# A change to a kernel

A Trainium2 kernel in raw Bass. Each change is traced through the code before it is run; then its result is given, and at the end why.

## The inputs

The reference program's inputs, by name, type and shape:

~~~text
x: float32 [16, 256, 2048]
ctx_1024: float32 [16, 256, 512]
g_xattn: float32 [1]
g_ffn: float32 [1]
L0_xattn_Wq: float32 [256, 256]
L0_xattn_Wk: float32 [256, 256]
L0_xattn_Wv: float32 [256, 256]
L0_xattn_Wskip: float32 [256, 256]
L0_ffn_lora_A: float32 [8, 16, 2048]
L0_ffn_lora_B: float32 [8, 2048, 16]
L0_ffn_W: float32 [2048, 2048]
L0_ffn_bias: float32 [2048]
L0_ffn_lora_weights: float32 [8]
~~~

## The kernel

This version passes the check below. Parts that the changes do not touch are left out, as marked.

~~~python
from contextlib import ExitStack
import concourse.bass as bass
from concourse import mybir
F32 = mybir.dt.float32
F16 = mybir.dt.float16
U32 = mybir.dt.uint32
ALU = mybir.AluOpType
ACT = mybir.ActivationFunctionType
AX = mybir.AxisListType
RMAX = bass.bass_isa.ReduceOp.max
P = 128
EXPONENT = 0x7F800000
TINY = 1e-30
EPS = 1e-5
U_EXP = 10
P_EXP = 14
IN_EXP = 6
GV_EXP = -7
W_EXP = 14
LORA_SCALE = 2.0
def flamingo_kernel(nc, x, ctx_in, g_xattn, g_ffn, wq, wk, wv, wskip, lora_a, lora_b, w, bias,
                    lora_weights, out):
    B, C, N = x.shape
    M = ctx_in.shape[2]
    NADAPT, RANK, D = lora_a.shape
    O = w.shape[0]
    CT = C // P
    MT = M // P
    CH = 512
    NQ = N // CH
    TPC = CH // P
    TPB = N // P
    KT = D // P
    OC = O // CH
    ST = B * C // P
    XPB = CT * NQ
    assert CT == 2 and MT == 4 and NQ == 4 and TPC == 4 and NADAPT * RANK == P
    x1_dram = nc.dram_tensor("x1_scratch", [B, C, N], F32, kind="Internal").ap()
# ... lines 39 to 43 left out
    with ExitStack() as outer:
        def sem(name):
            return outer.enter_context(nc.semaphore(name))
        def keep(name, shape, dt):
            return outer.enter_context(nc.sbuf_tensor(name, shape, dt))
        ident = keep("ident", [P, P], F32)
        xring = keep("xring", [P, 4, D], F32)
        u2 = keep("u2", [P, D], F32)
        bt = keep("bt", [P, O], F32)
        biasg = keep("biasg", [P, O], F32)
        tg = keep("tg", [P, 2], F32)
        coef = keep("coef", [P, 1], F32)
        wabs = keep("wabs", [P, O * D // (P * 1024)], F32)
        minus_half = keep("minus_half", [P, 2], F32)
        idle_pool = keep("idle_pool", [P, 1], F32)
        idle_dve = keep("idle_dve", [P, 1], F32)
        a_nat = xring[:, 1, :]
        w_stage = [xring[:, 2 + i, :].rearrange("p (t d) -> p t d", t=4) for i in range(2)]
        b_nat = u2[:, :].rearrange("p (t n r) -> p t n r", n=NADAPT, r=RANK)
        s_ident0 = sem("s_ident0")
        s_ident = sem("s_ident")
        s_lora_in = sem("s_lora_in")
        s_wstage = [sem("s_wstage0"), sem("s_wstage1")]
        def load_w_block(eng, blk):
            oc, db = blk // 4, blk % 4
            src = w[oc * CH:(oc + 1) * CH, db * 512:(db + 1) * 512].rearrange("(t p) d -> p t d", p=P)
            eng.dma_start(w_stage[blk % 2], src).then_inc(s_wstage[blk % 2], 16)
        with ExitStack() as phase:
            def sb(name, shape, dt):
                return phase.enter_context(nc.sbuf_tensor(name, shape, dt))
            def ps(name):
                return phase.enter_context(nc.psum_tensor(name, [P, CH], F32))
# ... lines 76 to 107 left out
            cscale = sb("cscale", [P, 1], F32)
            e_scale = sb("e_scale", [P, 2], F32)
            a_att = sb("a_att", [P, 2], F32)
            nmax = sb("nmax", [P, 4], F32)
            nbias = sb("nbias", [P, 4], F32)
            rsum = sb("rsum", [P, 4], F32)
            rinv = sb("rinv", [P, 4], F32)
# ... lines 115 to 141 left out
            s_scanned = sem("s_scanned")
# ... lines 143 to 153 left out
            s_ctxl = sem("s_ctxl")
            s_gvh = sem("s_gvh")
            s_gv = sem("s_gv")
            s_energy = sem("s_energy")
            s_nmax = sem("s_nmax")
            s_nbias = sem("s_nbias")
            s_exp = sem("s_exp")
# ... lines 161 to 167 left out
            s_gv_ps = sem("s_gv_ps")
# ... lines 169 to 173 left out
            SCANS = O * D // (P * 1024)
            SPB = SCANS // B
            assert SPB == 2
            w_pieces = w.rearrange("o (h d) -> (o h) d", d=1024).rearrange("(n p) d -> n p d", p=P)
            LAG = 7
            def piece(b, par, s, first):
                if first and s < LAG:
                    return None
                q, rest = divmod(s - LAG if s >= LAG else s - LAG + TPB, 2 * CT)
                return (b, par, q, rest // 2, rest % 2) if s >= LAG else (b - 1, 1 - par, q, rest // 2, rest % 2)
            GV = {9: 0, 10: 1, 11: 2, 12: 3}
            def batches(emit, eng):
                emit(0, 0, True, False)
                with eng.Fori(0, (B - 2) // 2) as i:
                    emit(2 * i + 1, 1, False, False)
                    emit(2 * i + 2, 0, False, False)
                emit(B - 1, (B - 1) % 2, False, True)
            with nc.Block() as block:
                @block.sync
                def _(sp):
# ... lines 194 to 197 left out
                    def load_x(b, par, q):
                        sp.dma_start(xb[:, par, :, q * CH:(q + 1) * CH], x_rows[b, :, :, q * CH:(q + 1) * CH]
                                     ).then_inc(s_x_in[par][q], 16)
# ... lines 201 to 209 left out
                        load_x(0, 0, q)
                    sp.dma_start(biasg[:, :], bias.rearrange("(a n) -> a n", a=1).to_broadcast([P, O])
                                 ).then_inc(s_bias_in, 16)
                    sp.dma_start(a_nat, lora_a.rearrange("n r d -> (n r) d")).then_inc(s_lora_in, 16)
                    for n in range(NADAPT):
                        sp.dma_start(coef[n * RANK:(n + 1) * RANK, :],
                                     lora_weights[n:n + 1].rearrange("(a n) -> a n", a=1).to_broadcast([RANK, 1])
                                     ).then_inc(s_lora_in, 16)
                    load_w_block(sp, 0)
                    load_w_block(sp, 1)
                    for n in range(NADAPT):
                        sp.dma_start(b_nat[:, :, n, :], lora_b[n].rearrange("(p t) r -> p t r", p=P)
                                     ).then_inc(s_lora_in, 16)
                    def emit(b, par, first, last):
                        if not last:
                            sp.wait_ge(s_ctxl, b + 1)
# ... lines 226 to 231 left out
                                if not first:
                                    sp.wait_ge(s_x1_stored[q], 16 * CT * b)
                                load_x(b + 1, 1 - par, q)
                        for q in range(2):
                            for ct in range(CT):
                                store_x1(b, par, q, ct, XPB * b + CT * q + ct)
                    batches(emit, sp)
# ... lines 239 to 254 left out
                    def u_low(b, q):
                        for ct in range(CT):
                            pool.wait_ge(s_uh, 8 * b + 2 * q + ct + 1)
                            cols = slice(q * CH, (q + 1) * CH)
                            nc.gpsimd.tensor_tensor(ul[:, ct, cols], u32[:, ct, :], uh[:, ct, cols],
                                                    ALU.subtract).then_inc(s_ul, 1)
# ... lines 261 to 274 left out
                    def emit(b, par, first, last):
                        if not last:
                            ctx_max(b + 1)
                        u_low(b, 2)
                        u_low(b, 3)
                        if not last:
                            rstd_of(b + 1, 1 - par)
                            u_low(b + 1, 0)
                            u_low(b + 1, 1)
                    batches(emit, pool)
                @block.scalar
                def _(act):
                    act.wait_ge(s_gates_in, 32)
                    nc.scalar.activation(tg[:, :], gates[:, :], ACT.Tanh).then_inc(s_tanh, 1)
                    def ctx_high(b):
                        act.wait_ge(s_csc, 4 * b + 4)
# ... lines 291 to 369 left out
                def _(dve):
# ... lines 371 to 385 left out
                    def normalise(b, par, q):
                        if q == 0:
                            dve.wait_ge(s_rstd, b + 1)
                            dve.wait_ge(s_mean, b + 1)
                        for ct in range(CT):
                            n = 8 * b + 2 * q + ct
                            if not (isinstance(n, int) and n < 2):
                                dve.wait_ge(s_ul, n - 1)
                            nc.vector.tensor_scalar(u32[:, ct, :], xb[:, par, ct, q * CH:(q + 1) * CH],
                                                    mean[:, par, ct:ct + 1], rstd[:, par, ct:ct + 1],
                                                    ALU.subtract, ALU.mult).then_inc(s_u32, 1)
# ... lines 397 to 425 left out
                    def gv_low(b, par, k):
                        dve.wait_ge(s_gvh, 4 * b + k + 1)
                        dst, hi = (gl[:, par, k, :], gh[:, par, k, :]) if k < 2 else \
                            (vl[:, par, 2 * k - 4:2 * k - 2, :].rearrange("p t c -> p (t c)"),
                             vh[:, par, 2 * k - 4:2 * k - 2, :].rearrange("p t c -> p (t c)"))
                        nc.vector.scalar_tensor_tensor(out=dst, in0=ps_gv[k][:, :], scalar=2.0 ** GV_EXP, in1=hi,
                                                       op0=ALU.mult, op1=ALU.subtract).then_inc(s_gv, 1)
# ... lines 433 to 442 left out
                    def row_sum(j, s):
                        dve.wait_ge(s_exp, j + 1)
                        nc.vector.reciprocal(rinv[:, s % 4:s % 4 + 1], rsum[:, s % 4:s % 4 + 1]).then_inc(s_rinv, 1)
# ... lines 446 to 508 left out
                    def emit(b, par, first, last):
                        for s in range(TPB):
                            j = TPB * b + s
                            if not last and s - 1 in GV:
                                gv_low(b + 1, 1 - par, GV[s - 1])
                            row_max(b, par, s)
                            if not (first and s < 1):
                                row_sum(j - 1, (s - 1) % TPB)
# ... lines 517 to 541 left out
                                    normalise(b + 1, 1 - par, 0)
                                if s == 14:
                                    normalise(b + 1, 1 - par, 1)
                    STATS = {3: 0, 6: 1, 9: 2, 11: 3}
                    batches(emit, dve)
                    row_sum(TPB * B - 1, TPB - 1)
                    for s in (TPB - 3, TPB - 2, TPB - 1):
                        p_low(TPB * (B - 1) + s, s)
                    add_piece(piece(B - 1, (B - 1) % 2, TPB - 1, False))
                    for s in range(LAG):
                        add_piece(piece(B, B % 2, s, False))
                @block.tensor
                def _(pe):
                    def split_product(dst, terms, finish):
                        ops = [(lo_l if k == 2 else hi_l, lo_r if k == 1 else hi_r)
# ... lines 557 to 605 left out
                    def transpose_p(j, s):
                        pe.wait_ge(s_pn, j + 1)
                        if not (isinstance(j, int) and j < 2):
                            pe.wait_ge(s_ptl, j - 1)
                        for mt in range(MT):
                            ins = nc.tensor.transpose(ps_t[s % 2][:, mt * P:(mt + 1) * P],
                                                      pf[:, s % 4, mt * P:(mt + 1) * P], ident[:, :])
                        ins.then_inc(s_t, 1)
                    def sum_piece(what, first, last):
                        b, par, q, ct, is_att = what
                        n = XPB * b + CT * q + ct
                        cols = slice(q * CH, (q + 1) * CH)
                        rows = slice(ct * P, (ct + 1) * P)
                        k = 2 * ct + is_att
                        if q == 0 and first:
                            pe.wait_ge(s_gv, k + 1)
                        elif q == 1 and not last:
                            pe.wait_ge(s_gv, 4 * (b + 1) + k + 1)
                        else:
                            pe.wait_ge(s_x1 if is_att else s_skip_add, n - 1)
                        if not is_att:
                            split_product(ps_s[ct][:, :],
# ... lines 628 to 637 left out
                    def emit(b, par, first, last):
                        for s in range(TPB):
                            energy(b, par, s, first)
                            if not last and s in GV:
                                k = GV[s]
                                pe.wait_ge(s_x1 if k % 2 else s_skip_add, XPB * b + k // 2 + 1)
                                g_or_v(b + 1, 1 - par, k)
                            if piece(b, par, s, first):
                                sum_piece(piece(b, par, s, first), first, last)
                            if not (first and s < 2):
                                transpose_p(TPB * b + s - 2, (s - 2) % TPB)
                    batches(emit, pe)
                    for s in range(LAG):
                        sum_piece(piece(B, B % 2, s, False), False, False)
                        if s < 2:
                            transpose_p(TPB * B + s - 2, TPB + s - 2)
        with ExitStack() as phase:
            def sb(name, shape, dt):
                return phase.enter_context(nc.sbuf_tensor(name, shape, dt))
            def ps(name):
                return phase.enter_context(nc.psum_tensor(name, [P, CH], F32))
            wh = sb("wh", [P, OC * KT, CH], F16)
            wl = sb("wl", [P, OC * KT, CH], F16)
            u2h = sb("u2h", [P, 2, KT, P], F16)
            u2l = sb("u2l", [P, 2, KT, P], F16)
            fmax = sb("fmax", [P, 3], F32)
            fmaxa = sb("fmaxa", [P, 3], F32)
            fbound = sb("fbound", [P, 2], F32)
            fpow = sb("fpow", [P, 1], F32)
            frec = sb("frec", [P, 1], F32)
            fscale = sb("fscale", [P, 1], F32)
            a_ffn = sb("a_ffn", [P, 1], F32)
            stats2 = sb("stats2", [P, 4, 6], F32)
            mv2 = sb("mv2", [P, 2], F32)
            vare2 = sb("vare2", [P, 1], F32)
            rstd2 = sb("rstd2", [P, 1], F32)
            ps_w = [ps(f"ps_w{i}") for i in range(4)]
            ps_u = [ps("ps_u0"), ps("ps_u1")]
            ps_f = [ps("ps_f0"), ps("ps_f1")]
            s_bt_ps = sem("s_bt_ps")
            s_bt = sem("s_bt")
            s_fmax = sem("s_fmax")
            s_fmaxa = sem("s_fmaxa")
            s_fsc = sem("s_fsc")
            s_unit = sem("s_unit")
            s_wh = sem("s_wh")
            s_wl = sem("s_wl")
# ... lines 685 to 694 left out
            s_u2l = sem("s_u2l")
            s_f = sem("s_f")
            s_out = sem("s_out")
            def row_tiles(emit, eng):
                for r in range(4):
                    emit(r, 0, r, r == 0, False)
                with eng.Fori(1, ST // 4 - 1) as i:
                    for r in range(4):
                        emit(4 * i + r, i, r, False, False)
                for r in range(4):
                    emit(ST - 4 + r, ST // 4 - 1, r, False, r == 3)
            with nc.Block() as block:
                @block.sync
                def _(sp):
                    def load_row(i, r):
                        sp.dma_start(xring[:, r, :], x1_tiles[i, :, :]).then_inc(s_row_in[r], 16)
                    load_row(0, 0)
                    for blk in range(2, 16):
                        sp.wait_ge(s_unit, 4 * (blk - 1))
                        load_w_block(sp, blk)
                    sp.wait_ge(s_unit, OC * KT)
                    load_row(1, 1)
                    load_row(2, 2)
# ... lines 718 to 730 left out
                    row_tiles(emit, sp)
                    sp.wait_ge(s_out_stored, 16 * (ST - 1 + OC))
                @block.gpsimd
                def _(pool):
                    pool.wait_ge(s_fmax, 3)
                    nc.gpsimd.partition_all_reduce(fmaxa[:, :], fmax[:, :], P, RMAX).then_inc(s_fmaxa, 1)
                    def prepare(i, r):
                        pool.wait_ge(s_vare2, i + 1)
                        nc.gpsimd.tensor_tensor(rstd2[:, :], vare2[:, :], minus_half[:, 0:1],
                                                ALU.pow).then_inc(s_rstd2, 1)
                        pool.wait_ge(s_u2, i + 1)
                        nc.gpsimd.tensor_tensor(xring[:, r, :], xring[:, r, :], biasg[:, :],
                                                ALU.add).then_inc(s_xbias, 1)
                    def emit(i, f, r, first, last):
                        if not last:
                            prepare(i + 1, (r + 1) % 4)
                    prepare(0, 0)
                    row_tiles(emit, pool)
                @block.scalar
                def _(act):
                    act.wait_ge(s_fsc, 7)
                    with act.Fori(0, OC) as oc:
                        for kt in range(KT):
                            act.wait_ge(s_unit, KT * oc + kt + 1)
                            nc.scalar.activation(wh[:, bass.ds(KT * oc + kt, 1), :], ps_w[kt % 4][:, None, :],
                                                 ACT.Copy, scale=fscale[:, 0:1]).then_inc(s_wh, 1)
                    def u2_high(i, r):
                        for k in range(4):
                            act.wait_ge(s_ut, 4 * i + k + 1)
                            nc.scalar.activation(u2h[:, r % 2, 4 * k:4 * k + 4, :].rearrange("p t n -> p (t n)"),
                                                 ps_u[k % 2][:, :], ACT.Copy).then_inc(s_u2h, 1)
                    def emit(i, f, r, first, last):
                        if not last:
                            u2_high(i + 1, r + 1)
                    u2_high(0, 0)
                    row_tiles(emit, act)
                @block.vector
                def _(dve):
                    dve.wait_ge(s_lora_in, 16 * (1 + 2 * NADAPT))
                    for g in range(4):
                        dve.wait_ge(s_bt_ps, g + 1)
                        nc.vector.tensor_scalar(
                            bt[:, :].rearrange("q (p t) -> q t p", t=KT)[:, 4 * g:4 * g + 4, :],
                            ps_w[g][:, :].rearrange("q (t p) -> q t p", t=4), coef[:, 0:1], LORA_SCALE,
                            ALU.mult, ALU.mult).then_inc(s_bt, 1)
                    nc.vector.tensor_reduce(fmax[:, 0:1], a_nat, AX.X, ALU.max,
                                            apply_absolute_value=True).then_inc(s_fmax, 1)
                    nc.vector.tensor_reduce(fmax[:, 2:3], wabs[:, :], AX.X, ALU.max).then_inc(s_fmax, 1)
                    dve.wait_ge(s_bt, 4)
                    nc.vector.tensor_reduce(fmax[:, 1:2], bt[:, :], AX.X, ALU.max,
                                            apply_absolute_value=True).then_inc(s_fmax, 1)
                    dve.wait_ge(s_fmaxa, 1)
                    nc.vector.tensor_tensor(fbound[:, 0:1], fmaxa[:, 0:1], fmaxa[:, 1:2], ALU.mult).then_inc(s_fsc, 1)
                    dve.wait_ge(s_fsc, 1)
                    nc.vector.scalar_tensor_tensor(out=fbound[:, 1:2], in0=fbound[:, 0:1], scalar=float(P),
                                                   in1=fmaxa[:, 2:3], op0=ALU.mult, op1=ALU.add).then_inc(s_fsc, 1)
                    dve.wait_ge(s_fsc, 2)
                    nc.vector.tensor_scalar(frec[:, :], fbound[:, 1:2], TINY, None, ALU.max).then_inc(s_fsc, 1)
                    dve.wait_ge(s_fsc, 3)
                    nc.vector.tensor_scalar(fpow[:, :].bitcast(U32), frec[:, :].bitcast(U32), EXPONENT, None,
                                            ALU.bitwise_and).then_inc(s_fsc, 1)
                    dve.wait_ge(s_fsc, 4)
                    nc.vector.reciprocal(frec[:, :], fpow[:, :]).then_inc(s_fsc, 1)
                    nc.vector.tensor_scalar(a_ffn[:, :], fpow[:, :], tg[:, 1:2], 2.0 ** (-U_EXP - W_EXP),
                                            ALU.mult, ALU.mult).then_inc(s_fsc, 1)
                    dve.wait_ge(s_fsc, 6)
                    nc.vector.tensor_scalar(fscale[:, :], frec[:, :], 2.0 ** W_EXP, None, ALU.mult).then_inc(s_fsc, 1)
                    dve.wait_ge(s_fsc, 7)
                    def prepare(i, f, r):
                        dve.wait_ge(s_row_in[r], 16 * (f + 1))
                        for q in range(4):
                            nc.vector.bn_stats(stats2[:, q, :], xring[:, r, q * CH:(q + 1) * CH]).then_inc(s_stats2, 1)
                        dve.wait_ge(s_stats2, 4 * (i + 1))
                        nc.vector.tensor_copy(idle_dve[:, :], minus_half[:, 0:1])
                        nc.vector.bn_aggr(mv2[:, :], stats2[:, :, :].rearrange("p q s -> p (q s)")).then_inc(s_aggr2, 1)
                        dve.wait_ge(s_aggr2, i + 1)
                        nc.vector.tensor_scalar(vare2[:, :], mv2[:, 1:2], EPS, 2.0 ** (-2 * U_EXP),
                                                ALU.add, ALU.mult).then_inc(s_vare2, 1)
                        dve.wait_ge(s_rstd2, i + 1)
                        if not (isinstance(i, int) and i == 0):
                            dve.wait_ge(s_ut, 4 * i)
                        nc.vector.tensor_scalar(u2[:, :], xring[:, r, :], mv2[:, 0:1], rstd2[:, 0:1],
                                                ALU.subtract, ALU.mult).then_inc(s_u2, 1)
                    def u2_low(i, r, ks):
                        for k in ks:
                            dve.wait_ge(s_u2h, 4 * i + k + 1)
                            nc.vector.tensor_tensor(u2l[:, r % 2, 4 * k:4 * k + 4, :].rearrange("p t n -> p (t n)"),
                                                    ps_u[k % 2][:, :],
                                                    u2h[:, r % 2, 4 * k:4 * k + 4, :].rearrange("p t n -> p (t n)"),
                                                    ALU.subtract).then_inc(s_u2l, 1)
                    def finish(i, r, oc):
# ... lines 822 to 824 left out
                        o = xring[:, r, oc * CH:(oc + 1) * CH]
                        nc.vector.scalar_tensor_tensor(out=o, in0=ps_f[oc % 2][:, :], scalar=a_ffn[:, 0:1], in1=o,
                                                       op0=ALU.mult, op1=ALU.add).then_inc(s_out, 1)
                    prepare(0, 0, 0)
                    with dve.Fori(0, OC) as oc:
                        for kt in range(KT):
                            dve.wait_ge(s_wh, KT * oc + kt + 1)
                            n = bass.ds(KT * oc + kt, 1)
                            nc.vector.scalar_tensor_tensor(
                                out=wl[:, n, :], in0=ps_w[kt % 4][:, None, :], scalar=fscale[:, 0:1],
                                in1=wh[:, n, :], op0=ALU.mult, op1=ALU.subtract).then_inc(s_wl, 1)
                    u2_low(0, 0, range(4))
                    def emit(i, f, r, first, last):
                        if not last:
                            prepare(i + 1, f + (1 if r == 3 else 0), (r + 1) % 4)
                        finish(i, r, 0)
                        if not last:
                            u2_low(i + 1, r + 1, (0, 1))
                        finish(i, r, 1)
                        if not last:
                            u2_low(i + 1, r + 1, (2, 3))
                        finish(i, r, 2)
                        finish(i, r, 3)
                    row_tiles(emit, dve)
                @block.tensor
                def _(pe):
                    pe.wait_ge(s_lora_in, 16 * (1 + 2 * NADAPT))
                    for g in range(4):
                        for t in range(4):
                            ins = nc.tensor.transpose(ps_w[g][:, t * P:(t + 1) * P], b_nat[:, 4 * g + t, :, :].rearrange("p n r -> p (n r)"),
                                                      ident[:, :])
                        ins.then_inc(s_bt_ps, 1)
                    pe.wait_ge(s_bt, 4)
                    def unit(oc, kt):
                        if kt % 4 == 0:
                            pe.wait_ge(s_wstage[(kt // 4) % 2], 32 * oc + 16 * (kt // 8 + 1))
                        if not (isinstance(oc, int) and kt < 4):
                            pe.wait_ge(s_wl, KT * oc + kt - 3)
                        for t in range(4):
                            nc.tensor.matmul(ps_w[kt % 4][:, t * P:(t + 1) * P],
                                             w_stage[(kt // 4) % 2][:, t, (kt % 4) * P:(kt % 4 + 1) * P],
                                             ident[:, :], is_transpose=True, start=t == 0, stop=False)
                        nc.tensor.matmul(ps_w[kt % 4][:, :], a_nat[:, kt * P:(kt + 1) * P],
                                         bt[:, bass.ds(CH * oc, CH)], start=False, stop=True).then_inc(s_unit, 1)
                    for kt in range(KT):
                        unit(0, kt)
                    with pe.Fori(1, OC) as oc:
                        for kt in range(KT):
                            unit(oc, kt)
                    def transpose_rows(i, r, k):
                        n = 4 * i + k
                        if k == 0:
                            pe.wait_ge(s_u2, i + 1)
                        if not (isinstance(n, int) and n < 2):
                            pe.wait_ge(s_u2l, n - 1)
                        for t in range(4):
                            ins = nc.tensor.transpose(ps_u[k % 2][:, t * P:(t + 1) * P],
                                                      u2[:, (4 * k + t) * P:(4 * k + t + 1) * P], ident[:, :])
                        ins.then_inc(s_ut, 1)
                    def product(i, r, oc):
# ... lines 885 to 890 left out
                        for kt in range(KT):
# ... lines 892 to 895 left out
                            ins = nc.tensor.matmul(ps_f[oc % 2][:, :], lo, wh[:, n, :], start=False,
                                                   stop=kt == KT - 1)
                        ins.then_inc(s_f, 1)
                    for k in range(4):
                        transpose_rows(0, 0, k)
                    def emit(i, f, r, first, last):
                        product(i, r, 0)
                        if not last:
                            transpose_rows(i + 1, r + 1, 0)
                            transpose_rows(i + 1, r + 1, 1)
                        product(i, r, 1)
                        if not last:
                            transpose_rows(i + 1, r + 1, 2)
                            transpose_rows(i + 1, r + 1, 3)
                        product(i, r, 2)
                        product(i, r, 3)
                    row_tiles(emit, pe)
_INS = ["x", "ctx_1024", "g_xattn", "g_ffn", "L0_xattn_Wq", "L0_xattn_Wk", "L0_xattn_Wv", "L0_xattn_Wskip",
        "L0_ffn_lora_A", "L0_ffn_lora_B", "L0_ffn_W", "L0_ffn_bias", "L0_ffn_lora_weights"]
def kernel(**inputs):
# ... lines 916 to 921 left out
    for name in _INS:
        a = _np.ascontiguousarray(inputs[name])
        arrays[f"in_{name}"] = a
        args.append(nc.dram_tensor(f"in_{name}", a.shape, _mybir.dt.from_np(a.dtype), kind="ExternalInput").ap())
    args.append(nc.dram_tensor("out_0", inputs["x"].shape, _mybir.dt.float32, kind="ExternalOutput").ap())
# ... lines 927 to 930 left out
~~~

## The check

Each version is built for the chip and then run in the instruction-level simulator with its race detector on. The run must end, and the outputs must be finite and agree with the reference within bounds. A version can fail by a data race, a semaphore race, a deadlock, NaN or inf, wrong values, a read of memory that it has not written, or a refusal by the build. The simulator fills memory that was never written with NaN and refuses most reads of bytes that still belong to an earlier tile.

## Change 1, to the kernel above

~~~diff
--- before.py
+++ after.py
@@ -57,17 +57,22 @@
         minus_half = keep("minus_half", [P, 2], F32)
         idle_pool = keep("idle_pool", [P, 1], F32)
         idle_dve = keep("idle_dve", [P, 1], F32)
+        fscale = keep("fscale", [P, 1], F32)
+        a_ffn = keep("a_ffn", [P, 1], F32)
         a_nat = xring[:, 1, :]
-        w_stage = [xring[:, 2 + i, :].rearrange("p (t d) -> p t d", t=4) for i in range(2)]
+        w_stage = [t.rearrange("p (t d) -> p t d", t=4)
+                   for t in (xring[:, 2, :], xring[:, 3, :], xring[:, 0, :], u2[:, :])]
         b_nat = u2[:, :].rearrange("p (t n r) -> p t n r", n=NADAPT, r=RANK)
         s_ident0 = sem("s_ident0")
         s_ident = sem("s_ident")
         s_lora_in = sem("s_lora_in")
-        s_wstage = [sem("s_wstage0"), sem("s_wstage1")]
+        s_wstage = [sem(f"s_wstage{i}") for i in range(4)]
+        def stage_of(blk):
+            return blk % 4 if blk < 12 else blk % 2
         def load_w_block(eng, blk):
             oc, db = blk // 4, blk % 4
             src = w[oc * CH:(oc + 1) * CH, db * 512:(db + 1) * 512].rearrange("(t p) d -> p t d", p=P)
-            eng.dma_start(w_stage[blk % 2], src).then_inc(s_wstage[blk % 2], 16)
+            eng.dma_start(w_stage[stage_of(blk)], src).then_inc(s_wstage[stage_of(blk)], 16)
         with ExitStack() as phase:
             def sb(name, shape, dt):
                 return phase.enter_context(nc.sbuf_tensor(name, shape, dt))
@@ -108,6 +113,11 @@
             cscale = sb("cscale", [P, 1], F32)
             e_scale = sb("e_scale", [P, 2], F32)
             a_att = sb("a_att", [P, 2], F32)
+            fmax = sb("fmax", [P, 3], F32)
+            fmaxa = sb("fmaxa", [P, 3], F32)
+            fbound = sb("fbound", [P, 2], F32)
+            fpow = sb("fpow", [P, 1], F32)
+            frec = sb("frec", [P, 1], F32)
             nmax = sb("nmax", [P, 4], F32)
             nbias = sb("nbias", [P, 4], F32)
             rsum = sb("rsum", [P, 4], F32)
@@ -154,6 +164,9 @@
             s_ctxl = sem("s_ctxl")
             s_gvh = sem("s_gvh")
             s_gv = sem("s_gv")
+            s_fmax = sem("s_fmax")
+            s_fmaxa = sem("s_fmaxa")
+            s_fsc = sem("s_fsc")
             s_energy = sem("s_energy")
             s_nmax = sem("s_nmax")
             s_nbias = sem("s_nbias")
@@ -210,16 +223,18 @@
                         load_x(0, 0, q)
                     sp.dma_start(biasg[:, :], bias.rearrange("(a n) -> a n", a=1).to_broadcast([P, O])
                                  ).then_inc(s_bias_in, 16)
-                    sp.dma_start(a_nat, lora_a.rearrange("n r d -> (n r) d")).then_inc(s_lora_in, 16)
-                    for n in range(NADAPT):
-                        sp.dma_start(coef[n * RANK:(n + 1) * RANK, :],
-                                     lora_weights[n:n + 1].rearrange("(a n) -> a n", a=1).to_broadcast([RANK, 1])
-                                     ).then_inc(s_lora_in, 16)
-                    load_w_block(sp, 0)
-                    load_w_block(sp, 1)
-                    for n in range(NADAPT):
-                        sp.dma_start(b_nat[:, :, n, :], lora_b[n].rearrange("(p t) r -> p t r", p=P)
-                                     ).then_inc(s_lora_in, 16)
+                    def load_ffn_weights():
+                        sp.dma_start(a_nat, lora_a.rearrange("n r d -> (n r) d")).then_inc(s_lora_in, 16)
+                        for n in range(NADAPT):
+                            sp.dma_start(coef[n * RANK:(n + 1) * RANK, :],
+                                         lora_weights[n:n + 1].rearrange("(a n) -> a n", a=1).to_broadcast([RANK, 1])
+                                         ).then_inc(s_lora_in, 16)
+                        load_w_block(sp, 0)
+                        load_w_block(sp, 1)
+                        load_w_block(sp, 2)
+                        for n in range(NADAPT):
+                            sp.dma_start(b_nat[:, :, n, :], lora_b[n].rearrange("(p t) r -> p t r", p=P)
+                                         ).then_inc(s_lora_in, 16)
                     def emit(b, par, first, last):
                         if not last:
                             sp.wait_ge(s_ctxl, b + 1)
@@ -232,6 +247,8 @@
                                 if not first:
                                     sp.wait_ge(s_x1_stored[q], 16 * CT * b)
                                 load_x(b + 1, 1 - par, q)
+                        if first:
+                            load_ffn_weights()
                         for q in range(2):
                             for ct in range(CT):
                                 store_x1(b, par, q, ct, XPB * b + CT * q + ct)
@@ -282,6 +299,8 @@
                             u_low(b + 1, 0)
                             u_low(b + 1, 1)
                     batches(emit, pool)
+                    pool.wait_ge(s_fmax, 3)
+                    nc.gpsimd.partition_all_reduce(fmaxa[:, :], fmax[:, :], P, RMAX).then_inc(s_fmaxa, 1)
                 @block.scalar
                 def _(act):
                     act.wait_ge(s_gates_in, 32)
@@ -509,8 +528,11 @@
                     def emit(b, par, first, last):
                         for s in range(TPB):
                             j = TPB * b + s
-                            if not last and s - 1 in GV:
-                                gv_low(b + 1, 1 - par, GV[s - 1])
+                            if s - 1 in GV:
+                                if last:
+                                    bt_quarter(GV[s - 1])
+                                else:
+                                    gv_low(b + 1, 1 - par, GV[s - 1])
                             row_max(b, par, s)
                             if not (first and s < 1):
                                 row_sum(j - 1, (s - 1) % TPB)
@@ -542,6 +564,34 @@
                                     normalise(b + 1, 1 - par, 0)
                                 if s == 14:
                                     normalise(b + 1, 1 - par, 1)
+                            elif s == 5:
+                                dve.wait_ge(s_lora_in, 16 * (1 + 2 * NADAPT))
+                                max_of_lora(0, a_nat)
+                            elif s == 14:
+                                dve.wait_ge(s_gv, 4 * B + 4)
+                                max_of_lora(1, bt[:, :])
+                            elif s == 15:
+                                dve.wait_ge(s_scanned, SCANS)
+                                nc.vector.tensor_reduce(fmax[:, 2:3], wabs[:, :], AX.X, ALU.max).then_inc(s_fmax, 1)
+                    def bt_quarter(k):
+                        dve.wait_ge(s_gv_ps, 4 * B + k + 1)
+                        nc.vector.tensor_scalar(
+                            bt[:, :].rearrange("q (p t) -> q t p", t=KT)[:, 4 * k:4 * k + 4, :],
+                            ps_gv[k][:, :].rearrange("q (t p) -> q t p", t=4), coef[:, 0:1], LORA_SCALE,
+                            ALU.mult, ALU.mult).then_inc(s_gv, 1)
+                    def max_of_lora(i, t):
+                        nc.vector.tensor_reduce(fmax[:, i:i + 1], t, AX.X, ALU.max,
+                                                apply_absolute_value=True).then_inc(s_fmax, 1)
+                    def ffn_scale():
+                        dve.wait_ge(s_fmaxa, 1)
+                        nc.vector.tensor_tensor(fbound[:, 0:1], fmaxa[:, 0:1], fmaxa[:, 1:2], ALU.mult).then_inc(s_fsc, 1)
+                        dve.wait_ge(s_fsc, 1)
+                        nc.vector.scalar_tensor_tensor(out=fbound[:, 1:2], in0=fbound[:, 0:1], scalar=float(P),
+                                                       in1=fmaxa[:, 2:3], op0=ALU.mult, op1=ALU.add).then_inc(s_fsc, 1)
+                        dve.wait_ge(s_fsc, 2)
+                        power_of_two(fpow[:, :], frec[:, :], fscale[:, :], fbound[:, 1:2], W_EXP, s_fsc, 2)
+                        nc.vector.tensor_scalar(a_ffn[:, :], fpow[:, :], tg[:, 1:2], 2.0 ** (-U_EXP - W_EXP),
+                                                ALU.mult, ALU.mult).then_inc(s_fsc, 1)
                     STATS = {3: 0, 6: 1, 9: 2, 11: 3}
                     batches(emit, dve)
                     row_sum(TPB * B - 1, TPB - 1)
@@ -550,6 +600,8 @@
                     add_piece(piece(B - 1, (B - 1) % 2, TPB - 1, False))
                     for s in range(LAG):
                         add_piece(piece(B, B % 2, s, False))
+                        if s == 2:
+                            ffn_scale()
                 @block.tensor
                 def _(pe):
                     def split_product(dst, terms, finish):
@@ -611,7 +663,15 @@
                             ins = nc.tensor.transpose(ps_t[s % 2][:, mt * P:(mt + 1) * P],
                                                       pf[:, s % 4, mt * P:(mt + 1) * P], ident[:, :])
                         ins.then_inc(s_t, 1)
-                    def sum_piece(what, first, last):
+                    def transpose_lora_b(k):
+                        if k == 0:
+                            pe.wait_ge(s_lora_in, 16 * (1 + 2 * NADAPT))
+                        for t in range(4):
+                            ins = nc.tensor.transpose(ps_gv[k][:, t * P:(t + 1) * P],
+                                                      b_nat[:, 4 * k + t, :, :].rearrange("p n r -> p (n r)"),
+                                                      ident[:, :])
+                        ins.then_inc(s_gv_ps, 1)
+                    def sum_piece(what, first):
                         b, par, q, ct, is_att = what
                         n = XPB * b + CT * q + ct
                         cols = slice(q * CH, (q + 1) * CH)
@@ -619,7 +679,7 @@
                         k = 2 * ct + is_att
                         if q == 0 and first:
                             pe.wait_ge(s_gv, k + 1)
-                        elif q == 1 and not last:
+                        elif q == 1:
                             pe.wait_ge(s_gv, 4 * (b + 1) + k + 1)
                         else:
                             pe.wait_ge(s_x1 if is_att else s_skip_add, n - 1)
@@ -638,17 +698,20 @@
                     def emit(b, par, first, last):
                         for s in range(TPB):
                             energy(b, par, s, first)
-                            if not last and s in GV:
+                            if s in GV:
                                 k = GV[s]
                                 pe.wait_ge(s_x1 if k % 2 else s_skip_add, XPB * b + k // 2 + 1)
-                                g_or_v(b + 1, 1 - par, k)
+                                if last:
+                                    transpose_lora_b(k)
+                                else:
+                                    g_or_v(b + 1, 1 - par, k)
                             if piece(b, par, s, first):
-                                sum_piece(piece(b, par, s, first), first, last)
+                                sum_piece(piece(b, par, s, first), first)
                             if not (first and s < 2):
                                 transpose_p(TPB * b + s - 2, (s - 2) % TPB)
                     batches(emit, pe)
                     for s in range(LAG):
-                        sum_piece(piece(B, B % 2, s, False), False, False)
+                        sum_piece(piece(B, B % 2, s, False), False)
                         if s < 2:
                             transpose_p(TPB * B + s - 2, TPB + s - 2)
         with ExitStack() as phase:
@@ -660,13 +723,6 @@
             wl = sb("wl", [P, OC * KT, CH], F16)
             u2h = sb("u2h", [P, 2, KT, P], F16)
             u2l = sb("u2l", [P, 2, KT, P], F16)
-            fmax = sb("fmax", [P, 3], F32)
-            fmaxa = sb("fmaxa", [P, 3], F32)
-            fbound = sb("fbound", [P, 2], F32)
-            fpow = sb("fpow", [P, 1], F32)
-            frec = sb("frec", [P, 1], F32)
-            fscale = sb("fscale", [P, 1], F32)
-            a_ffn = sb("a_ffn", [P, 1], F32)
             stats2 = sb("stats2", [P, 4, 6], F32)
             mv2 = sb("mv2", [P, 2], F32)
             vare2 = sb("vare2", [P, 1], F32)
@@ -674,11 +730,6 @@
             ps_w = [ps(f"ps_w{i}") for i in range(4)]
             ps_u = [ps("ps_u0"), ps("ps_u1")]
             ps_f = [ps("ps_f0"), ps("ps_f1")]
-            s_bt_ps = sem("s_bt_ps")
-            s_bt = sem("s_bt")
-            s_fmax = sem("s_fmax")
-            s_fmaxa = sem("s_fmaxa")
-            s_fsc = sem("s_fsc")
             s_unit = sem("s_unit")
             s_wh = sem("s_wh")
             s_wl = sem("s_wl")
@@ -695,6 +746,7 @@
             s_u2l = sem("s_u2l")
             s_f = sem("s_f")
             s_out = sem("s_out")
+            ROWS_AT = {6: 0, 8: 1, 11: 2, 14: 3}
             def row_tiles(emit, eng):
                 for r in range(4):
                     emit(r, 0, r, r == 0, False)
@@ -708,9 +760,12 @@
                 def _(sp):
                     def load_row(i, r):
                         sp.dma_start(xring[:, r, :], x1_tiles[i, :, :]).then_inc(s_row_in[r], 16)
-                    load_row(0, 0)
-                    for blk in range(2, 16):
-                        sp.wait_ge(s_unit, 4 * (blk - 1))
+                    load_w_block(sp, 3)
+                    for blk in range(4, 16):
+                        if blk == 14:
+                            sp.wait_ge(s_unit, 4 * 11)
+                            load_row(0, 0)
+                        sp.wait_ge(s_unit, 4 * (blk - 1 if blk >= 14 else blk - 3))
                         load_w_block(sp, blk)
                     sp.wait_ge(s_unit, OC * KT)
                     load_row(1, 1)
@@ -732,8 +787,6 @@
                     sp.wait_ge(s_out_stored, 16 * (ST - 1 + OC))
                 @block.gpsimd
                 def _(pool):
-                    pool.wait_ge(s_fmax, 3)
-                    nc.gpsimd.partition_all_reduce(fmaxa[:, :], fmax[:, :], P, RMAX).then_inc(s_fmaxa, 1)
                     def prepare(i, r):
                         pool.wait_ge(s_vare2, i + 1)
                         nc.gpsimd.tensor_tensor(rstd2[:, :], vare2[:, :], minus_half[:, 0:1],
@@ -748,66 +801,45 @@
                     row_tiles(emit, pool)
                 @block.scalar
                 def _(act):
-                    act.wait_ge(s_fsc, 7)
-                    with act.Fori(0, OC) as oc:
-                        for kt in range(KT):
-                            act.wait_ge(s_unit, KT * oc + kt + 1)
-                            nc.scalar.activation(wh[:, bass.ds(KT * oc + kt, 1), :], ps_w[kt % 4][:, None, :],
-                                                 ACT.Copy, scale=fscale[:, 0:1]).then_inc(s_wh, 1)
-                    def u2_high(i, r):
-                        for k in range(4):
+                    def w_high(oc, kt):
+                        act.wait_ge(s_unit, KT * oc + kt + 1)
+                        nc.scalar.activation(wh[:, bass.ds(KT * oc + kt, 1), :], ps_w[kt % 4][:, None, :],
+                                             ACT.Copy, scale=fscale[:, 0:1]).then_inc(s_wh, 1)
+                    def u2_high(i, r, ks):
+                        for k in ks:
                             act.wait_ge(s_ut, 4 * i + k + 1)
                             nc.scalar.activation(u2h[:, r % 2, 4 * k:4 * k + 4, :].rearrange("p t n -> p (t n)"),
                                                  ps_u[k % 2][:, :], ACT.Copy).then_inc(s_u2h, 1)
                     def emit(i, f, r, first, last):
                         if not last:
-                            u2_high(i + 1, r + 1)
-                    u2_high(0, 0)
+                            u2_high(i + 1, r + 1, range(4))
+                    with act.Fori(0, OC - 1) as oc:
+                        for kt in range(KT):
+                            w_high(oc, kt)
+                    for kt in range(KT):
+                        w_high(OC - 1, kt)
+                        if kt in ROWS_AT:
+                            u2_high(0, 0, [ROWS_AT[kt]])
                     row_tiles(emit, act)
                 @block.vector
                 def _(dve):
-                    dve.wait_ge(s_lora_in, 16 * (1 + 2 * NADAPT))
-                    for g in range(4):
-                        dve.wait_ge(s_bt_ps, g + 1)
-                        nc.vector.tensor_scalar(
-                            bt[:, :].rearrange("q (p t) -> q t p", t=KT)[:, 4 * g:4 * g + 4, :],
-                            ps_w[g][:, :].rearrange("q (t p) -> q t p", t=4), coef[:, 0:1], LORA_SCALE,
-                            ALU.mult, ALU.mult).then_inc(s_bt, 1)
-                    nc.vector.tensor_reduce(fmax[:, 0:1], a_nat, AX.X, ALU.max,
-                                            apply_absolute_value=True).then_inc(s_fmax, 1)
-                    nc.vector.tensor_reduce(fmax[:, 2:3], wabs[:, :], AX.X, ALU.max).then_inc(s_fmax, 1)
-                    dve.wait_ge(s_bt, 4)
-                    nc.vector.tensor_reduce(fmax[:, 1:2], bt[:, :], AX.X, ALU.max,
-                                            apply_absolute_value=True).then_inc(s_fmax, 1)
-                    dve.wait_ge(s_fmaxa, 1)
-                    nc.vector.tensor_tensor(fbound[:, 0:1], fmaxa[:, 0:1], fmaxa[:, 1:2], ALU.mult).then_inc(s_fsc, 1)
-                    dve.wait_ge(s_fsc, 1)
-                    nc.vector.scalar_tensor_tensor(out=fbound[:, 1:2], in0=fbound[:, 0:1], scalar=float(P),
-                                                   in1=fmaxa[:, 2:3], op0=ALU.mult, op1=ALU.add).then_inc(s_fsc, 1)
-                    dve.wait_ge(s_fsc, 2)
-                    nc.vector.tensor_scalar(frec[:, :], fbound[:, 1:2], TINY, None, ALU.max).then_inc(s_fsc, 1)
-                    dve.wait_ge(s_fsc, 3)
-                    nc.vector.tensor_scalar(fpow[:, :].bitcast(U32), frec[:, :].bitcast(U32), EXPONENT, None,
-                                            ALU.bitwise_and).then_inc(s_fsc, 1)
-                    dve.wait_ge(s_fsc, 4)
-                    nc.vector.reciprocal(frec[:, :], fpow[:, :]).then_inc(s_fsc, 1)
-                    nc.vector.tensor_scalar(a_ffn[:, :], fpow[:, :], tg[:, 1:2], 2.0 ** (-U_EXP - W_EXP),
-                                            ALU.mult, ALU.mult).then_inc(s_fsc, 1)
-                    dve.wait_ge(s_fsc, 6)
-                    nc.vector.tensor_scalar(fscale[:, :], frec[:, :], 2.0 ** W_EXP, None, ALU.mult).then_inc(s_fsc, 1)
-                    dve.wait_ge(s_fsc, 7)
-                    def prepare(i, f, r):
-                        dve.wait_ge(s_row_in[r], 16 * (f + 1))
-                        for q in range(4):
+                    def row_stats(i, f, r, qs):
+                        if qs[0] == 0:
+                            dve.wait_ge(s_row_in[r], 16 * (f + 1))
+                        for q in qs:
                             nc.vector.bn_stats(stats2[:, q, :], xring[:, r, q * CH:(q + 1) * CH]).then_inc(s_stats2, 1)
+                    def row_aggregate(i):
                         dve.wait_ge(s_stats2, 4 * (i + 1))
                         nc.vector.tensor_copy(idle_dve[:, :], minus_half[:, 0:1])
                         nc.vector.bn_aggr(mv2[:, :], stats2[:, :, :].rearrange("p q s -> p (q s)")).then_inc(s_aggr2, 1)
                         dve.wait_ge(s_aggr2, i + 1)
                         nc.vector.tensor_scalar(vare2[:, :], mv2[:, 1:2], EPS, 2.0 ** (-2 * U_EXP),
                                                 ALU.add, ALU.mult).then_inc(s_vare2, 1)
+                    def row_normalise(i, r):
                         dve.wait_ge(s_rstd2, i + 1)
-                        if not (isinstance(i, int) and i == 0):
+                        if isinstance(i, int) and i == 0:
+                            dve.wait_ge(s_unit, KT * (OC - 1))
+                        else:
                             dve.wait_ge(s_ut, 4 * i)
                         nc.vector.tensor_scalar(u2[:, :], xring[:, r, :], mv2[:, 0:1], rstd2[:, 0:1],
                                                 ALU.subtract, ALU.mult).then_inc(s_u2, 1)
@@ -825,18 +857,30 @@
                         o = xring[:, r, oc * CH:(oc + 1) * CH]
                         nc.vector.scalar_tensor_tensor(out=o, in0=ps_f[oc % 2][:, :], scalar=a_ffn[:, 0:1], in1=o,
                                                        op0=ALU.mult, op1=ALU.add).then_inc(s_out, 1)
-                    prepare(0, 0, 0)
-                    with dve.Fori(0, OC) as oc:
+                    def w_low(oc, kt):
+                        dve.wait_ge(s_wh, KT * oc + kt + 1)
+                        n = bass.ds(KT * oc + kt, 1)
+                        nc.vector.scalar_tensor_tensor(
+                            out=wl[:, n, :], in0=ps_w[kt % 4][:, None, :], scalar=fscale[:, 0:1],
+                            in1=wh[:, n, :], op0=ALU.mult, op1=ALU.subtract).then_inc(s_wl, 1)
+                    with dve.Fori(0, OC - 1) as oc:
                         for kt in range(KT):
-                            dve.wait_ge(s_wh, KT * oc + kt + 1)
-                            n = bass.ds(KT * oc + kt, 1)
-                            nc.vector.scalar_tensor_tensor(
-                                out=wl[:, n, :], in0=ps_w[kt % 4][:, None, :], scalar=fscale[:, 0:1],
-                                in1=wh[:, n, :], op0=ALU.mult, op1=ALU.subtract).then_inc(s_wl, 1)
-                    u2_low(0, 0, range(4))
+                            w_low(oc, kt)
+                    for kt in range(KT):
+                        w_low(OC - 1, kt)
+                        if kt < 2:
+                            row_stats(0, 0, 0, (2 * kt, 2 * kt + 1))
+                        if kt == 2:
+                            row_aggregate(0)
+                        if kt == 3:
+                            row_normalise(0, 0)
+                        if kt in ROWS_AT:
+                            u2_low(0, 0, [ROWS_AT[kt]])
                     def emit(i, f, r, first, last):
                         if not last:
-                            prepare(i + 1, f + (1 if r == 3 else 0), (r + 1) % 4)
+                            row_stats(i + 1, f + (1 if r == 3 else 0), (r + 1) % 4, range(4))
+                            row_aggregate(i + 1)
+                            row_normalise(i + 1, (r + 1) % 4)
                         finish(i, r, 0)
                         if not last:
                             u2_low(i + 1, r + 1, (0, 1))
@@ -848,27 +892,24 @@
                     row_tiles(emit, dve)
                 @block.tensor
                 def _(pe):
-                    pe.wait_ge(s_lora_in, 16 * (1 + 2 * NADAPT))
-                    for g in range(4):
-                        for t in range(4):
-                            ins = nc.tensor.transpose(ps_w[g][:, t * P:(t + 1) * P], b_nat[:, 4 * g + t, :, :].rearrange("p n r -> p (n r)"),
-                                                      ident[:, :])
-                        ins.then_inc(s_bt_ps, 1)
-                    pe.wait_ge(s_bt, 4)
                     def unit(oc, kt):
+                        stage = stage_of(4 * (OC - 1) + kt // 4) if isinstance(oc, int) and oc == OC - 1 else kt // 4
                         if kt % 4 == 0:
-                            pe.wait_ge(s_wstage[(kt // 4) % 2], 32 * oc + 16 * (kt // 8 + 1))
+                            if isinstance(oc, int) and oc == OC - 1:
+                                pe.wait_ge(s_wstage[stage], 16 * (OC + kt // 8))
+                            else:
+                                pe.wait_ge(s_wstage[stage], 16 * (oc + 1))
                         if not (isinstance(oc, int) and kt < 4):
                             pe.wait_ge(s_wl, KT * oc + kt - 3)
                         for t in range(4):
                             nc.tensor.matmul(ps_w[kt % 4][:, t * P:(t + 1) * P],
-                                             w_stage[(kt // 4) % 2][:, t, (kt % 4) * P:(kt % 4 + 1) * P],
+                                             w_stage[stage][:, t, (kt % 4) * P:(kt % 4 + 1) * P],
                                              ident[:, :], is_transpose=True, start=t == 0, stop=False)
                         nc.tensor.matmul(ps_w[kt % 4][:, :], a_nat[:, kt * P:(kt + 1) * P],
                                          bt[:, bass.ds(CH * oc, CH)], start=False, stop=True).then_inc(s_unit, 1)
                     for kt in range(KT):
                         unit(0, kt)
-                    with pe.Fori(1, OC) as oc:
+                    with pe.Fori(1, OC - 1) as oc:
                         for kt in range(KT):
                             unit(oc, kt)
                     def transpose_rows(i, r, k):
@@ -896,8 +937,10 @@
                             ins = nc.tensor.matmul(ps_f[oc % 2][:, :], lo, wh[:, n, :], start=False,
                                                    stop=kt == KT - 1)
                         ins.then_inc(s_f, 1)
-                    for k in range(4):
-                        transpose_rows(0, 0, k)
+                    for kt in range(KT):
+                        unit(OC - 1, kt)
+                        if kt in ROWS_AT:
+                            transpose_rows(0, 0, ROWS_AT[kt])
                     def emit(i, f, r, first, last):
                         product(i, r, 0)
                         if not last:
~~~

### Trace

1. Inventory, in diff order.
 - Outer: `fscale`, `a_ffn` become kept. `w_stage` grows to four: `xring` 2, `xring` 3, `xring` 0, `u2`. There are four `s_wstage` semaphores, and `stage_of` picks one.
 - Phase 1 buffers and semaphores: `fmax`, `fmaxa`, `fbound`, `fpow`, `frec`, `s_fmax`, `s_fmaxa`, `s_fsc` move in.
 - Phase 1 sync: the LoRA and W loads become `load_ffn_weights`, called in the first batch, with block 2 added.
 - Phase 1 gpsimd: the all-reduce is appended.
 - Phase 1 vector: `bt_quarter`, `max_of_lora`, `ffn_scale` are added, touching `ps_gv`, `bt`, `s_gv`.
 - Phase 1 tensor: `transpose_lora_b` into `ps_gv[k]`; `sum_piece` loses `last`.
 - Phase 2 declarations: the moved buffers go, as do `s_bt_ps` and `s_bt`; `ROWS_AT` is new.
 - Phase 2 sync: block 3, then 4 to 15, with row 0 loaded before block 14.
 - Phase 2 scalar, vector, tensor: the last `oc` is peeled from each loop, and row 0 is interleaved with it. `unit` gets new stages and counts.

2. Phase 1 counts. With O = D = 2048 (the code loads 16 blocks), OC = 4 and KT = 16. `transpose_lora_b(k)` runs at s = 9, 10, 11, 12 of the last batch, after `pe.wait_ge(s_x1 if k % 2 else s_skip_add, XPB * b + k // 2 + 1)`. DVE waits `s_gv_ps, 4 * B + k + 1` and raises `s_gv` to 4B+k+1. Does the next piece overwrite `ps_gv[k]` too early, if those banks are the piece banks? A q = 1 piece first appears at s = 11 and now always waits `4 * (b + 1) + k + 1`, which is 4B+k+1 for b = B-1. The quarter is therefore read before that piece is written. DVE reads quarter 0 at s = 10, and PE issued it at s = 9, so no cycle forms here.

3. Maxima and scale. `a_nat` is read at s = 5 after `s_lora_in` reaches 16*(1 + 2*NADAPT): one A load, NADAPT coefficients, NADAPT B loads. The count matches. `coef` is then also ready for `bt_quarter`. `bt` is reduced at s = 14 behind `s_gv >= 4B+4`; the last quarter is issued at s = 13. The third maximum waits `s_scanned, SCANS`, whose producer `scan` is left out. Pool waits for three `s_fmax`, and DVE waits for `s_fmaxa` only in the trailing s = 2. By then DVE has issued all three, so the exchange is acyclic in the printed lines. `power_of_two` is left out, as is whatever orders DVE after the Tanh that writes `tg`.

4. Stage reuse on the load side. Blocks 4..13 wait `4 * (blk - 3)`: block 4 waits 4 units (block 0 consumed), block 11 waits 32 (block 7), block 12 waits 36 (block 8), block 13 waits 40 (block 9). Block 14 goes to stage 0 after 52 units (block 12 consumed), and block 15 to stage 1 after 56. Row 0 enters `xring[:, 0, :]` after 44, when block 10 is consumed. Block 3 enters `u2` at the start of the second Block, after the phase 1 transposes of `b_nat`. Whether hidden phase 1 lines use `xring[:, 0, :]` is not printed.

5. Stage waits on PE. For oc = 0, 1, 2 the wait is 16, 32, 48 on each of the four stages. For oc = 3, kt = 0 and 4 give stages 0 and 1 at 64; kt = 8 and 12 give stages 0 and 1 at 80. Five loads on each of these two stages reach 80. These counts agree.

6. Row 0 interleave. DVE writes `u2` only after `dve.wait_ge(s_unit, KT * (OC - 1))` = 48; block 11, the last in `u2`, occupies units 44 to 47. PE transposes k = 0 after unit(3, 6), needing `s_u2 >= 1`. DVE reaches `row_normalise` after w_low(3, 3), which needs unit 52 only. k = 2 at kt = 11 needs `s_u2l >= 1`, issued at DVE's kt = 6; k = 3 at kt = 14 needs 2, issued at kt = 8. No wait points forward.

7. Bank reuse in `ps_w`. PE alternates four banks by kt % 4. Each unit must wait until the unit four earlier has been read by ACT (`w_high`) and DVE (`w_low`, which increments `s_wl`). The guard is
 `if not (isinstance(oc, int) and kt < 4):`
 `pe.wait_ge(s_wl, KT * oc + kt - 3)`.
 First trip: oc = 0, kt = 0..3, banks unused, wait rightly skipped. oc = 0, kt = 4: waits `s_wl >= 1`, so unit 0 is consumed. Middle trip: oc is the `pe.Fori(1, OC - 1)` variable, 1 or 2, not a Python int; kt = 0 of oc = 2 waits 32 - 3 = 29, so unit 28 is consumed.

8. Last trip: `unit(OC - 1, kt)` is called from a Python loop with oc = 3, an int. For kt = 0, 1, 2, 3 the guard's condition is true, so no `s_wl` wait is emitted. The needed values would be 45, 46, 47, 48. Does another wait supply them?
 - The last earlier one is unit(2, 15), with 32 + 15 - 3 = 44, which covers units up to 43 only.
 - `s_wstage[0] >= 64` comes from block 12, issued once `s_unit >= 36`. That says nothing about the reads of units 44 to 47.
 - Block 11's wait, earlier, rests on `s_unit >= 32`.
 - No `s_u2` or `s_u2l` wait is met before kt = 6.
 So unit 48 writes `ps_w[0]` with `start=t == 0` while ACT may still read unit 44 for `wh`, or DVE for `wl`. Units 49, 50 and 51 do the same to banks 1, 2 and 3 against units 45, 46 and 47.

9. Could the reads finish in time on every schedule? After unit 47, PE goes straight on to unit 48, and the reads of unit 47 wait for its own `s_unit` before they even start. ACT and DVE run on their own streams, and nothing makes PE wait for them until kt = 4, with `s_wl >= 49`. The Trainium skill's page on PSUM says a TensorE write and a ScalarE or VectorE access to one bank and quadrant at the same time is a collision, and that the bank must be guarded by semaphore. The guard is gone for four units.

10. Remaining places. In the last pass `w_high` waits `KT * oc + kt + 1` and `w_low` the matching `s_wh`, so the reads follow their own unit's completion. They do not hold back the next overwrite. `emit` for later rows keeps `s_ut, 4 * i` through the `else` branch. In this part only the int test changes meaning when the last `oc` is peeled.

11. Weighing. The counts of steps 2 to 6 close, apart from the unseen helpers and unseen uses of `xring`. Steps 7 and 8 leave write-after-read pairs on all four `ps_w` banks with no ordering, whatever the timing. If the overwrite really lands early, `wh` and `wl` would also take wrong values, but the race detector should object at the unordered access itself. No deadlock stands ahead of it in the printed lines. The forecast is a data race on `ps_w` at the start of the last output chunk.

Verdict before the run: it fails with a data race (chance of passing: 4 in 100).

### Result

The version failed with a data race.

~~~text
PsumBankConflict: PSUM bank conflict (core 0): PE WRITE(ps_w0) and the earlier Activation READ(ps_w0) both use PSUM bank 0, partitions 0-31, and nothing orders them: the earlier instruction is Activation instruction #1089 and engine PE is only synchronized with Activation instructions through #1088.
Prior Instruction I-4691 : ACT Activation out=[dt.float16@wh_set:R[Activation_tmp_4689][[32768, 128], [1, 512]]] in=[dt.float32@ps_w0_set:[[512, 128], [1, 512]], 0, dt.float32@fscale_set:[[1, 128], [1, 1]], 0] func=ActivationFunctionType.Copy  update:S[s_wh]++1
Current Instruction I-5831 :  PE Matmult wait:S[s_wstage0]>=64 out=[dt.float32@ps_w0_set:[[512, 128], [1, 128]]] in=[dt.float32@ident_set:[[128, 128], [1, 128]], dt.float32@xring_set+4096:[[8192, 128], [1, 128]]] start_tensor_calc=True stop_tensor_calc=False is_transpose=True tile_size=(128, 128) tile_position=(0, 0) 
~~~

## Trying a fix

Step 8 found it. The PE write to `ps_w0` waiting `s_wstage0` >= 64 is `unit(3, 0)`; Activation #1089 fits `w_high` of unit 44, and #1088 fits unit 43, the last covered by `s_wl` >= 44. The skip must hold only for `oc == 0`.

~~~diff
--- before.py
+++ after.py
@@ -900,5 +900,5 @@
                             else:
                                 pe.wait_ge(s_wstage[stage], 16 * (oc + 1))
-                        if not (isinstance(oc, int) and kt < 4):
+                        if not (isinstance(oc, int) and oc == 0 and kt < 4):
                             pe.wait_ge(s_wl, KT * oc + kt - 3)
                         for t in range(4):
~~~

Units 48 to 51 now wait for `s_wl` 45 to 48; each `w_low` follows its `w_high`, so both reads precede the overwrite. DVE reaches these counts in its `Fori`, before any row 0 wait, so no cycle forms. The remaining risk is a hidden fault: `w_low(3, 15)` now follows the last `u2_low` of row 0, and `product` has left-out waits. Its later chunks likely wait for `s_out`, which comes after that write, so a pass is expected. Chance of passing: 88 in 100.

The patched version passed the check.

The run confirms that ordering units 48 to 51 behind `s_wl` closes the race; the patched version was not run on a chip. The patch cures the fault by restoring the bank wait, and gives up only an overlap that was unsafe. Row 0 and the peeled last chunk stay as the change made them. The waits in `product` were guessed, being left out, and the pass does not show which wait orders `w_low(3, 15)`.

## Why change 1 failed

The rule that decides comes from the code: with four banks, a unit may overwrite its bank only after the unit four earlier has been read by ACT and DVE. Before the change, only the first chunk passed an int `oc`; chunks 1 to 3 came from `pe.Fori(1, OC)` and kept the `s_wl` wait. A chip would be exposed too, depending on timing (not run).

The trace in hindsight. The forecast of the trace was right, and step 8 decided it. Steps 3 and 4 left open what `power_of_two`, `scan`, the ordering after the Tanh and hidden uses of `xring[:, 0, :]` do; those lines are not printed. The patched version, which differs from the failing one only in the guard, shows that they do not fail the check. The stage counts of steps 4 and 5 and the interleave of step 6 recount correctly, and the same pass supports them; the "unit 52" of step 6 is the count `s_unit >= 52`, which unit 51 completes in the numbering of step 8.

To carry over. When a trip other than the first is peeled from a hardware loop into Python, recheck every `isinstance(oc, int)` guard that meant the first trip, and compute the waits that the peeled trip now skips.
